# A change to a kernel

A Trainium2 kernel in Tile for eight cores. Each change is traced through the code before it is run; then its result is given, and at the end why.

## The inputs

From the reference program:

~~~python
kernel_name = 'mk_adj_preln_d1_adj_r2_3ef6f4'
~~~

The reference program's inputs, by name, type and shape, before any split over the cores:

~~~text
x: bfloat16 [2048, 512]
adj: bfloat16 [2048, 2048]
L0_gnn_W1: bfloat16 [512, 64]
L0_gnn_W2: bfloat16 [64, 64]
L0_gnn_W3: bfloat16 [512, 64]
L0_gnn_U1_0: bfloat16 [512, 512]
L0_gnn_U1_1: bfloat16 [512, 512]
L0_gnn_U2_0: bfloat16 [512, 512]
L0_gnn_U2_1: bfloat16 [512, 512]
L0_gnn_gamma: bfloat16 [512]
L0_gnn_beta: bfloat16 [512]
~~~

## The kernel

This version passes the check below.

~~~python
import math
from concourse import mybir
from concourse.libnrt import PhysicalAddress, get_dma_mask_from_physical, logical_to_physical_core_id
from concourse.masks import make_identity
F32 = mybir.dt.float32
BF16 = mybir.dt.bfloat16
ALU = mybir.AluOpType
ACTF = mybir.ActivationFunctionType
AX = mybir.AxisListType
N = 2048
D = 512
DA = 64
EPS = 1e-5
NIT = 10
ND = 1408
NA = N - ND
FLOOR = 0.0999 / N
GROUPS = [list(range(8))]
def input_shard_spec():
    rows = (("core_a", "core_b", "hbm"), None)
    return {"x": rows, "adj": rows}
def kernel(tc, ins, outs):
    nc = tc.nc
    x, adj, out = ins["x"], ins["adj"], outs[0]
    V, S, G, T = nc.vector, nc.scalar, nc.gpsimd, nc.tensor
    SYNC = mybir.DependencyInfo(mybir.DependencyClass.Sync, mybir.DependencyReason.DATA)
    E = mybir.EngineType
    with (
        tc.sbuf_pool(name="const", bufs=1) as cp,
        tc.sbuf_pool(name="work", bufs=2) as wp,
        tc.psum_pool(name="psL", bufs=3) as psL,
        tc.psum_pool(name="psT", bufs=2) as psT,
        tc.manual_schedule(engines={E.PE, E.DVE, E.Activation, E.Pool}),
    ):
        def acc_tile(shape):
            return psL.tile(shape, F32, name="pl")
        def tr_tile(shape, dt=BF16):
            return psT.tile(shape, dt, name="pt")
        S.preload_act_table_set("natural_log_exp_and_others")
        warm_src = cp.tile([128, 512], BF16, name="warm_src")
        V.memset(warm_src[:], 0.0)
        x_sb = cp.tile([128, 2, D], BF16, name="x_sb")
        for t in range(2):
            nc.sync.dma_start(out=x_sb[:, t, :], in_=x[t * 128 : (t + 1) * 128, :])
        W1 = cp.tile([128, 4, DA], BF16, name="W1")
        WKQ = cp.tile([128, 4, 2 * DA], BF16, name="WKQ")
        W2 = cp.tile([DA, DA], BF16, name="W2")
        nc.sync.dma_start(out=WKQ[:, :, :DA], in_=ins["L0_gnn_W3"][:, :].rearrange("(k p) m -> p k m", p=128))
        nc.sync.dma_start(out=W1[:], in_=ins["L0_gnn_W1"][:, :].rearrange("(k p) m -> p k m", p=128))
        nc.sync.dma_start(out=W2[:], in_=ins["L0_gnn_W2"][:, :])
        adj_sb = cp.tile([128, 2, N], BF16, name="adj_sb")
        for t in range(2):
            nc.sync.dma_start(out=adj_sb[:, t, :], in_=adj[t * 128 : (t + 1) * 128, :])
        gam = cp.tile([128, D], BF16, name="gam")
        bet = cp.tile([128, D], BF16, name="bet")
        ident = cp.tile([128, 128], BF16, name="ident")
        make_identity(nc, ident[:])
        eps_t = cp.tile([128, 1], F32, name="eps_t")
        G.memset(eps_t[:], EPS)
        ones = cp.tile([128, 1], BF16, name="ones")
        G.memset(ones[:], 1.0)
        tab = cp.tile([128, 2, NIT + 1], F32, name="tab")
        for n in range(NIT):
            G.memset(tab[:, 0, n : n + 1], 0.5 ** (n + 1))
            G.memset(tab[:, 1, n : n + 1], -(0.5 ** (n + 1)))
        G.memset(tab[:, 0, NIT : NIT + 1], 0.5 ** NIT)
        G.memset(tab[:, 1, NIT : NIT + 1], 0.0)
        oF = [cp.tile([128, 7, D], BF16, name="oF%d" % t) for t in range(2)]
        G.memset(oF[0][:], 0.0)
        def warm(src, count, wid=512):
            pt = tr_tile([128, 512], F32)
            for _ in range(count):
                T.matmul(pt[:, :wid], lhsT=src[:, :128], rhs=src[:, :wid], start=True, stop=True)
        def copy(eng, dst, src):
            if eng == "v":
                V.tensor_copy(out=dst, in_=src)
            else:
                S.activation(out=dst, in_=src, func=ACTF.Copy)
        def gather(dst, src, pat):
            with tc.collective(replica_groups=GROUPS, shared_outs=[dst], sems=1) as cc:
                (recv,) = cc.sems
                inc = cc.remote_dma_broadcast_einops(dst, src, remote_sem=recv, repeat=pat)
                cc.wait_inc(recv, inc, acquire=[dst])
        def rstd_of(mv, tag):
            rstd = wp.tile([128, 1], F32, name="rstd_" + tag)
            S.activation(out=rstd[:], in_=mv[:, 1:2], func=ACTF.Ln, bias=eps_t[:], scale=1.0)
            S.activation(out=rstd[:], in_=rstd[:], func=ACTF.Exp, scale=-0.5)
            return rstd
        def stats(src, tag):
            st = wp.tile([128, 6], F32, name="st_" + tag)
            V.bn_stats(out=st[:], in_=src)
            mv = wp.tile([128, 2], F32, name="mv_" + tag)
            V.bn_aggr(out=mv[:], in_=st[:])
            return mv
        warm(warm_src, 9)
        h = cp.tile([128, 2, D], BF16, name="h")
        hT = cp.tile([128, 4, 256], BF16, name="hT")
        w1t = cp.tile([DA, 4, 128], BF16, name="w1t")
        mvs = [stats(x_sb[:, t, :], "a") for t in range(2)]
        rss = [rstd_of(mvs[t], "a") for t in range(2)]
        for t in range(2):
            hn = wp.tile([128, D], BF16, name="hn")
            V.tensor_scalar(out=hn[:], in0=x_sb[:, t, :], scalar1=mvs[t][:, 0:1], scalar2=rss[t][:], op0=ALU.subtract, op1=ALU.mult)
            V.tensor_scalar(out=h[:, t, :], in0=hn[:], scalar1=0.0, scalar2=None, op0=ALU.max)
        pw = tr_tile([DA, 4, 128])
        for k in range(4):
            T.transpose(pw[:, k, :], W1[:, k, :], ident[:])
        copy("s", w1t[:], pw[:])
        def transp(src2, dst, t):
            pt = tr_tile([128, 4, 128])
            for k in range(4):
                T.transpose(pt[:, k, :], src2[:, t, k * 128 : (k + 1) * 128], ident[:])
            return lambda eng: copy(eng, dst[:, :, t * 128 : (t + 1) * 128], pt[:])
        def proj(lo, eng):
            dst = cp.tile([DA, 256], BF16, name="pj%d" % lo)
            pk = acc_tile([DA, 256])
            for k in range(4):
                T.matmul(pk[:], lhsT=WKQ[:, k, lo : lo + DA], rhs=hT[:, k, :], start=(k == 0), stop=(k == 3))
            copy(eng, dst[:], pk[:])
            return dst
        warm(warm_src, 1)
        transp(h, hT, 0)("v")
        warm(warm_src, 1)
        transp(h, hT, 1)("s")
        warm(warm_src, 2)
        kt = proj(0, "v")
        KT0 = cp.tile([DA, 8, 256], BF16, name="KT0")
        gather(KT0[:], kt[:], "R p f -> S p R f")
        pw2 = acc_tile([128, 4, DA])
        for k in range(4):
            T.matmul(pw2[:, k, :], lhsT=w1t[:, k, :], rhs=W2[:], start=True, stop=True)
        copy("v", WKQ[:, :, DA:], pw2[:])
        warm(warm_src, 2)
        qt = proj(DA, "v")
        adjT = cp.tile([128, 16, 256], BF16, name="adjT")
        def adj_block(t, b, eng):
            pt = tr_tile([128, 4, 128])
            for k in range(4):
                j = b * 4 + k
                T.transpose(pt[:, k, :], adj_sb[:, t, j * 128 : (j + 1) * 128], ident[:])
            copy(eng, adjT[:, b * 4 : b * 4 + 4, t * 128 : (t + 1) * 128], pt[:])
        for b, e in enumerate("sv"):
            adj_block(0, b, e)
        warm(warm_src, 3)
        hF = cp.tile([128, 16, D], BF16, name="hF")
        gather(hF[:], h[:], "R p t d -> S p (R t) d")
        G.memset(oF[1][:], 0.0)
        def half_logits(qt, t, rhs):
            pl = acc_tile([128, 1024])
            for b in range(2):
                T.matmul(pl[:, b * 512 : (b + 1) * 512], lhsT=qt[:, t * 128 : (t + 1) * 128], rhs=rhs(b), start=True, stop=True)
            return pl
        class Row:
            def __init__(self, key):
                self.P = cp.tile([128, N], BF16, name="P" + key)
                self.mx = wp.tile([128, 2], F32, name="mx")
                self.nm = wp.tile([128, 1], F32, name="nm")
                self.ss = wp.tile([128, 2], F32, name="ss")
                self.stot = wp.tile([128, 1], F32, name="stot")
                self.w = wp.tile([128, 1], F32, name="w")
                self.fac = wp.tile([128, 2, NIT + 1], F32, name="fac")
                self.df = wp.tile([128, NIT + 1], F32, name="df")
                self.th = wp.tile([128, 1], F32, name="th")
                self.lim = wp.tile([128, 1], F32, name="lim")
                self.half = [None, None]
            def max(self, c):
                return V.reduce_max(out=self.mx[:, c : c + 1], in_=self.half[c][:], axis=AX.X)
            def neg_max(self):
                V.tensor_scalar(out=self.nm[:], in0=self.mx[:, 0:1], scalar1=self.mx[:, 1:2], scalar2=-1.0, op0=ALU.max, op1=ALU.mult)
            def exp(self, c):
                S.activation(out=self.P[:, c * 1024 : (c + 1) * 1024], in_=self.half[c][:], func=ACTF.Exp,
                             bias=self.nm[:], scale=1.0, accum_out=self.ss[:, c : c + 1])
            def total(self):
                G.tensor_tensor(out=self.stot[:], in0=self.ss[:, 0:1], in1=self.ss[:, 1:2], op=ALU.add)
            def start(self):
                S.activation(out=self.w[:], in_=self.stot[:], func=ACTF.Ln, scale=FLOOR)
                S.activation(out=self.th[:], in_=self.w[:], func=ACTF.Exp, scale=0.5)
                S.activation(out=self.fac[:], in_=tab[:], func=ACTF.Exp, scale=self.w[:])
            def factors(self):
                G.tensor_scalar(out=self.lim[:], in0=self.stot[:], scalar1=0.1, scalar2=None, op0=ALU.mult)
                G.tensor_tensor(out=self.df[:], in0=self.fac[:, 1, :], in1=self.fac[:, 0, :], op=ALU.subtract)
            def act(self):
                self.rl = wp.tile([128, 1], F32, name="rl")
                self.sg = wp.tile([128, 1], F32, name="sg")
                ja = wp.tile([128, NA], BF16, name="ja")
                jb = wp.tile([128, NA], BF16, name="jb")
                S.activation(out=ja[:], in_=self.P[:, ND:], func=ACTF.Relu, bias=self.th[:], scale=-1.0, accum_out=self.rl[:])
                S.activation(out=jb[:], in_=self.P[:, ND:], func=ACTF.Sign, bias=self.th[:], scale=-1.0, accum_out=self.sg[:])
                return jb
            def dve(self, cols):
                jv = wp.tile([128, N], BF16, name="jv")
                self.dr = wp.tile([128, 1], F32, name="dr")
                V.scalar_tensor_tensor(out=jv[:, :cols], in0=self.P[:, :cols], scalar=self.th[:], in1=self.P[:, :cols],
                                       op0=ALU.is_lt, op1=ALU.mult, accum_out=self.dr[:])
            def slack(self):
                u = wp.tile([128, 1], F32, name="u")
                G.tensor_scalar(out=u[:], in0=self.sg[:], scalar1=float(NA), scalar2=self.th[:], op0=ALU.add, op1=ALU.mult)
                u2 = wp.tile([128, 1], F32, name="u2")
                G.tensor_scalar(out=u2[:], in0=u[:], scalar1=-0.5, scalar2=self.rl[:], op0=ALU.mult, op1=ALU.add)
                u3 = wp.tile([128, 1], F32, name="u3")
                G.tensor_tensor(out=u3[:], in0=u2[:], in1=self.lim[:], op=ALU.add)
                return u3
            def upd(self, n, room):
                q = wp.tile([128, 1], F32, name="q")
                G.tensor_scalar(out=q[:], in0=self.dr[:], scalar1=room[:], scalar2=self.df[:, n + 1 : n + 2], op0=ALU.is_le, op1=ALU.mult)
                G.tensor_scalar(out=self.th[:], in0=q[:], scalar1=self.fac[:, 0, n + 1 : n + 2], scalar2=self.th[:], op0=ALU.add, op1=ALU.mult)
        class Filler:
            def __init__(self, gen):
                self.gen, self.pend = gen(self), []
            def later(self, d, fn):
                self.pend.append([d, fn])
            def slot(self):
                for p in self.pend:
                    p[0] -= 1
                due = [p for p in self.pend if p[0] <= 0]
                self.pend = [p for p in self.pend if p[0] > 0]
                for p in due:
                    p[1]()
                if self.gen is not None and next(self.gen, 0) == 0:
                    self.gen = None
            def flush(self):
                while self.gen is not None or self.pend:
                    self.slot()
        def step(r, n, fill=None):
            jb = r.act()
            r.dve(ND)
            r.upd(n, r.slack())
            if fill is not None:
                fill.slot()
                if fill.gen is None and n >= NIT - 3:
                    warm(jb, 6)
        def search(rows, fill):
            a, b = rows
            a.dve(N)
            a.upd(0, a.lim)
            b.start()
            b.factors()
            step(a, 1, fill)
            for n in range(NIT - 1):
                step(b, n, fill)
                if n + 2 < NIT:
                    step(a, n + 2, fill)
            fill.flush()
        def mask_chunk(r, A, rw, c):
            sl = slice(c * 512, (c + 1) * 512)
            V.scalar_tensor_tensor(out=A[:, sl], in0=r.P[:, sl], scalar=r.th[:], in1=r.P[:, sl],
                                   op0=ALU.is_ge, op1=ALU.mult, accum_out=rw[:, c : c + 1])
        def inv_sum(rw, key):
            ri = cp.tile([128, 1], F32, name="ri" + key)
            V.reduce_sum(out=rw[:, 4:5], in_=rw[:, 0:4], axis=AX.X)
            V.reciprocal(out=ri[:], in_=rw[:, 4:5])
            return ri
        def col_chunk(A, AT, t, b, eng):
            pt = tr_tile([128, 4, 128])
            for k in range(4):
                j = b * 4 + k
                T.transpose(pt[:, k, :], A[:, j * 128 : (j + 1) * 128], ident[:])
            copy(eng, AT[:, b * 4 : b * 4 + 4, t * 128 : (t + 1) * 128], pt[:])
        def mm(po, AT, t, X, at, js, first=0, last=15):
            for j in js:
                T.matmul(po[:], lhsT=AT[:, j, t * 128 : (t + 1) * 128], rhs=X[:, at(j), :], start=(j == first), stop=(j == last))
        def masked(r, key):
            A = wp.tile([128, N], BF16, name="A")
            rw = wp.tile([128, 5], F32, name="rw")
            for c in range(4):
                mask_chunk(r, A, rw, c)
            return A, inv_sum(rw, key)
        def apply(A, AT, t, po, X, at, engs, mid=(), late=()):
            mul = lambda c: mm(po, AT, t, X, at, range(4 * c, 4 * c + 4))
            col_chunk(A, AT, t, 0, engs[0])
            col_chunk(A, AT, t, 1, engs[1])
            for fn in mid:
                fn()
            mul(0)
            col_chunk(A, AT, t, 2, engs[2])
            mul(1)
            col_chunk(A, AT, t, 3, engs[3])
            mul(2)
            for fn in late:
                fn()
            mul(3)
        at0 = lambda j: j
        at1 = lambda j: (j % 8) * 2 + j // 8
        def prep(r, mk):
            a, b = r
            a.exp(0)
            a.exp(1)
            b.half[1] = mk()
            a.total()
            b.max(1)
            b.neg_max()
            a.start()
            a.factors()
            b.exp(0)
            b.exp(1)
            b.total()
        ra, rb = Row("00"), Row("01")
        k0 = lambda c: (lambda b: KT0[:, 4 * c + 2 * b : 4 * c + 2 * b + 2, :])
        ra.half[0] = half_logits(qt, 0, k0(0))
        ra.half[1] = half_logits(qt, 0, k0(1))
        rb.half[0] = half_logits(qt, 1, k0(0))
        for b in (2, 3):
            adj_block(0, b, "s")
        adj_block(1, 0, "s")
        adj_block(1, 1, "s")
        first = ra.max(0)
        U = {}
        late = []
        for nm in ("U1_1", "U2_1", "U1_0", "U2_0"):
            U[nm] = cp.tile([128, 4, D], BF16, name=nm)
            late.append(nc.sync.dma_start(out=U[nm][:], in_=ins["L0_gnn_" + nm][:, :].rearrange("(k p) m -> p k m", p=128)))
        late.append(nc.sync.dma_start(out=gam[:], in_=ins["L0_gnn_gamma"][:].unsqueeze(0).to_broadcast([128, D])))
        late.append(nc.sync.dma_start(out=bet[:], in_=ins["L0_gnn_beta"][:].unsqueeze(0).to_broadcast([128, D])))
        for i in late:
            tc.add_manual_dep(i.ins, first.ins.name, SYNC, reason="keep the queues free for the key exchange")
        kq = cp.tile([128, 2, 128], BF16, name="kq")
        pks = []
        for t in range(2):
            pk = tr_tile([128, 128], F32)
            for k in range(4):
                T.matmul(pk[:], lhsT=hT[:, k, t * 128 : (t + 1) * 128], rhs=WKQ[:, k, :], start=(k == 0), stop=(k == 3))
            pks.append(pk)
        ra.max(1)
        ra.neg_max()
        for t in range(2):
            copy("v", kq[:, t, :], pks[t][:])
        rb.max(0)
        adj_block(1, 2, "v")
        adj_block(1, 3, "v")
        prep((ra, rb), lambda: half_logits(qt, 1, k0(1)))
        kqF = cp.tile([128, 16, 128], BF16, name="kqF")
        gather(kqF[:], kq[:], "R p t d -> S p (R t) d")
        rs = cp.tile([128, 2], F32, name="rs")
        Xf1 = cp.tile([128, 2, D], BF16, name="Xf1")
        Xf1T = cp.tile([128, 4, 256], BF16, name="Xf1T")
        wv = cp.tile([128, 2, D], BF16, name="wv")
        wF = cp.tile([128, 16, D], BF16, name="wF")
        def scaled(dst, po, sc):
            return lambda: S.activation(out=dst, in_=po[:], func=ACTF.Copy, scale=sc)
        def adj_mm(Xown, Xfull, t, per):
            po = acc_tile([128, D])
            T.matmul(po[:], lhsT=ident[:], rhs=Xown[:, t, :], start=True, stop=False)
            for j in range(0, 16, per):
                mm(po, adjT, t, Xfull, at0, range(j, min(16, j + per)), first=-1)
                yield 1
            return po
        def proj_mm(po, XT, t, Wt, first=True, last=True):
            for k in range(4):
                T.matmul(po[:], lhsT=XT[:, k, t * 128 : (t + 1) * 128], rhs=Wt[:, k, :], start=(first and k == 0), stop=(last and k == 3))
        def fill0(f):
            pr = acc_tile([128, 2])
            for t in range(2):
                for j in range(16):
                    T.matmul(pr[:, t : t + 1], lhsT=adjT[:, j, t * 128 : (t + 1) * 128], rhs=ones[:], start=(j == 0), stop=(j == 15))
            def norm():
                V.tensor_scalar(out=rs[:], in0=pr[:], scalar1=1.0, scalar2=1e-12, op0=ALU.add, op1=ALU.max)
                V.reciprocal(out=rs[:], in_=rs[:])
            f.later(2, norm)
            yield 1
            for t in range(2):
                po = yield from adj_mm(h, hF, t, 4)
                f.later(2, scaled(Xf1[:, t, :], po, rs[:, t : t + 1]))
            e = transp(Xf1, Xf1T, 0)
            f.later(2, lambda e=e: e("v"))
            yield 1
            yield 1
            e = transp(Xf1, Xf1T, 1)
            f.later(2, lambda e=e: e("v"))
            po = acc_tile([128, D])
            proj_mm(po, Xf1T, 0, U["U1_1"])
            f.later(3, lambda po=po: copy("s", wv[:, 0, :], po[:]))
            yield 1
            yield 1
            po = acc_tile([128, D])
            proj_mm(po, Xf1T, 1, U["U1_1"])
            f.later(2, lambda po=po: copy("s", wv[:, 1, :], po[:]))
            yield 1
            yield 1
            f.later(2, lambda: gather(wF[:], wv[:], "R p t d -> S p (R t) d"))
        f0 = Filler(fill0)
        search((ra, rb), f0)
        f0.flush()
        AT0 = cp.tile([128, 16, 256], BF16, name="AT0")
        kt1 = cp.tile([DA, 2, 128], BF16, name="kt1")
        qt1 = cp.tile([DA, 256], BF16, name="qt1")
        KT1 = [cp.tile([DA, 8, 128], BF16, name="KT1%d" % t) for t in range(2)]
        rows0 = (ra, rb)
        ra, rb = Row("10"), Row("11")
        ri0 = [None, None]
        kq1 = [cp.tile([128, 128], BF16, name="kq1%d" % t) for t in range(2)]
        pk = [None, None]
        def kq_cols(t):
            pt = tr_tile([DA, 2, 128])
            T.transpose(pt[:, 0, :], kq1[t][:, :DA], ident[:])
            T.transpose(pt[:, 1, :], kq1[t][:, DA:], ident[:])
            copy("s", kt1[:, t, :], pt[:, 0, :])
            copy("s", qt1[:, t * 128 : (t + 1) * 128], pt[:, 1, :])
            gather(KT1[t][:], kt1[:, t, :], "R p f -> S p R f")
        def scale_kq(t):
            S.activation(out=kq1[t][:], in_=pk[t][:], func=ACTF.Copy, scale=ri0[t][:])
        k1 = lambda t: (lambda b: KT1[t][:, 4 * b : 4 * b + 4, :])
        px = [None, None]
        pk[0] = acc_tile([128, 128])
        A, ri0[0] = masked(rows0[0], "00")
        apply(A, AT0, 0, pk[0], kqF, at0, "ssss", mid=[lambda: step(rows0[1], NIT - 1)])
        scale_kq(0)
        kq_cols(0)
        pk[1] = acc_tile([128, 128])
        A, ri0[1] = masked(rows0[1], "01")
        def early():
            ra.half[0] = half_logits(qt1, 0, k1(0))
        apply(A, AT0, 1, pk[1], kqF, at0, "ssvs", late=[early])
        ra.max(0)
        scale_kq(1)
        kq_cols(1)
        rb.half[0] = half_logits(qt1, 1, k1(0))
        rb.max(0)
        px[0] = tr_tile([128, D], F32)
        mm(px[0], AT0, 0, hF, at0, range(0, 4))
        ra.half[1] = half_logits(qt1, 0, k1(1))
        ra.max(1)
        ra.neg_max()
        mm(px[0], AT0, 0, hF, at0, range(4, 16))
        prep((ra, rb), lambda: half_logits(qt1, 1, k1(1)))
        px[1] = tr_tile([128, D], F32)
        mm(px[1], AT0, 1, hF, at0, range(16))
        base = cp.tile([128, 2, D], F32, name="base")
        xb = cp.tile([128, 2, D], F32, name="xb")
        vv = cp.tile([128, 2, D], BF16, name="vv")
        vF = cp.tile([128, 16, D], BF16, name="vF")
        Xa1 = cp.tile([128, 2, D], BF16, name="Xa1")
        Xa1T = cp.tile([128, 4, 256], BF16, name="Xa1T")
        def fill1(f):
            scaled(Xa1[:, 0, :], px[0], ri0[0][:])()
            yield 1
            scaled(Xa1[:, 1, :], px[1], ri0[1][:])()
            e = transp(Xa1, Xa1T, 0)
            f.later(1, lambda e=e: e("v"))
            yield 1
            e = transp(Xa1, Xa1T, 1)
            f.later(1, lambda e=e: e("v"))
            yield 1
            for t in range(2):
                po = acc_tile([128, D])
                proj_mm(po, Xa1T, t, U["U2_1"])
                f.later(2, lambda po=po, t=t: copy("s", vv[:, t, :], po[:]))
                yield 1
            f.later(2, lambda: gather(vF[:], vv[:], "R p t d -> S p (R t) d"))
            for t in range(2):
                po = acc_tile([128, D])
                T.matmul(po[:], lhsT=ident[:], rhs=h[:, t, :], start=True, stop=False)
                proj_mm(po, Xf1T, t, U["U1_0"], first=False, last=False)
                yield 1
                proj_mm(po, Xa1T, t, U["U2_0"], first=False)
                f.later(2, lambda po=po, t=t: copy("s", base[:, t, :], po[:]))
                yield 1
            for t in range(2):
                po = yield from adj_mm(wv, wF, t, 6)
                f.later(2, lambda po=po, t=t: V.scalar_tensor_tensor(out=base[:, t, :], in0=po[:], scalar=rs[:, t : t + 1], in1=base[:, t, :], op0=ALU.mult, op1=ALU.add))
        f1 = Filler(fill1)
        search((ra, rb), f1)
        f1.flush()
        for t in range(2):
            G.tensor_tensor(out=xb[:, t, :], in0=x_sb[:, t, :], in1=bet[:], op=ALU.add)
        def to_root(cc, t, src):
            for arm in tc.SwitchCoreId([E.Pool], n=128):
                rank = arm.logical % 8
                phys = [logical_to_physical_core_id(arm.logical - rank + r, arm.node_id_4) for r in range(8)]
                mask = [get_dma_mask_from_physical(phys[r], phys[0]) for r in range(8)]
                if rank:
                    root = PhysicalAddress.from_phys(phys[0], node_id=arm.node_id_4)
                    cc.remote_dma(oF[t][:, rank - 1, :], src[:], remote_sem=cc.sems[t], pid=root.pnc, routing_id=root.rid, dma_engine_mask=mask[rank])
                else:
                    cc.wait_entry_barrier(synchronizes=[oF[t][:]])
                    cc.wait_inc(cc.sems[t], sum(bin(m).count("1") for m in mask[1:]), acquire=[oF[t][:]])
        AT1 = cp.tile([128, 16, 256], BF16, name="AT1")
        rows1 = (ra, rb)
        ri1 = [None, None]
        po = [None, None]
        po[0] = acc_tile([128, D])
        A, ri1[0] = masked(ra, "10")
        apply(A, AT1, 0, po[0], vF, at1, "ssss", mid=[lambda: step(rb, NIT - 1)])
        po[1] = acc_tile([128, D])
        A, ri1[1] = masked(rb, "11")
        apply(A, AT1, 1, po[1], vF, at1, "ssss")
        with tc.collective(replica_groups=GROUPS, shared_outs=[o[:] for o in oF], sems=2) as cc:
            for t in range(2):
                y = wp.tile([128, D], F32, name="y")
                V.scalar_tensor_tensor(out=y[:], in0=po[t][:], scalar=ri1[t][:], in1=base[:, t, :], op0=ALU.mult, op1=ALU.add)
                mv = stats(y[:], "b")
                rstd = rstd_of(mv, "b")
                V.scalar_tensor_tensor(out=y[:], in0=y[:], scalar=mv[:, 0:1], in1=gam[:], op0=ALU.subtract, op1=ALU.mult)
                o_sb = cp.tile([128, D], BF16, name="o%d" % t)
                V.scalar_tensor_tensor(out=o_sb[:], in0=y[:], scalar=rstd[:], in1=xb[:, t, :], op0=ALU.mult, op1=ALU.add)
                to_root(cc, t, o_sb)
                rows = out[:, :].rearrange("(r t p) d -> p t r d", t=2, p=128)[:, t]
                nc.sync.dma_start(out=rows[:, 0], in_=o_sb[:])
                nc.sync.dma_start(out=rows[:, 1:], in_=oF[t][:])
~~~

## The check

Each version is built for the chip and then run in the instruction-level simulator with its race detector on. The run must end, and the outputs must be finite and agree with the reference within bounds. A version can fail by a data race, a semaphore race, a deadlock, NaN or inf, wrong values, a read of memory that it has not written, or a refusal by the build. The simulator fills memory that was never written with NaN and refuses most reads of bytes that still belong to an earlier tile. Tile gives a tile its slot at its first write; tiles of one tag take their slots in the order in which the code first writes them, while other ready work may be reordered; a deadlock over slots is found when the kernel is built.

## Change 1, to the kernel above

~~~diff
--- before.py
+++ after.py
@@ -65,10 +65,11 @@
             G.memset(tab[:, 1, n : n + 1], -(0.5 ** (n + 1)))
         G.memset(tab[:, 0, NIT : NIT + 1], 0.5 ** NIT)
         G.memset(tab[:, 1, NIT : NIT + 1], 0.0)
-        oF = [cp.tile([128, 7, D], BF16, name="oF%d" % t) for t in range(2)]
-        G.memset(oF[0][:], 0.0)
+        oF = [[cp.tile([128, m, D], BF16, name="oF%d%d" % (t, m)) for m in (3, 4)] for t in range(2)]
+        for o in oF[0]:
+            G.memset(o[:], 0.0)
         def warm(src, count, wid=512):
-            pt = tr_tile([128, 512], F32)
+            pt = acc_tile([128, 512])
             for _ in range(count):
                 T.matmul(pt[:, :wid], lhsT=src[:, :128], rhs=src[:, :wid], start=True, stop=True)
         def copy(eng, dst, src):
@@ -141,10 +142,11 @@
             copy(eng, adjT[:, b * 4 : b * 4 + 4, t * 128 : (t + 1) * 128], pt[:])
         for b, e in enumerate("sv"):
             adj_block(0, b, e)
-        warm(warm_src, 3)
+        warm(warm_src, 2)
         hF = cp.tile([128, 16, D], BF16, name="hF")
         gather(hF[:], h[:], "R p t d -> S p (R t) d")
-        G.memset(oF[1][:], 0.0)
+        for o in oF[1]:
+            G.memset(o[:], 0.0)
         def half_logits(qt, t, rhs):
             pl = acc_tile([128, 1024])
             for b in range(2):
@@ -208,7 +210,12 @@
             def __init__(self, gen):
                 self.gen, self.pend = gen(self), []
             def later(self, d, fn):
-                self.pend.append([d, fn])
+                p = [d, fn]
+                self.pend.append(p)
+                return p
+            def done(self, p):
+                while any(p is o for o in self.pend):
+                    yield 1
             def slot(self):
                 for p in self.pend:
                     p[0] -= 1
@@ -265,7 +272,7 @@
             for c in range(4):
                 mask_chunk(r, A, rw, c)
             return A, inv_sum(rw, key)
-        def apply(A, AT, t, po, X, at, engs, mid=(), late=()):
+        def apply(A, AT, t, po, X, at, engs, mid=(), late=(), idle=0):
             mul = lambda c: mm(po, AT, t, X, at, range(4 * c, 4 * c + 4))
             col_chunk(A, AT, t, 0, engs[0])
             col_chunk(A, AT, t, 1, engs[1])
@@ -275,6 +282,8 @@
             col_chunk(A, AT, t, 2, engs[2])
             mul(1)
             col_chunk(A, AT, t, 3, engs[3])
+            if idle:
+                warm(warm_src, idle)
             mul(2)
             for fn in late:
                 fn()
@@ -301,8 +310,6 @@
         rb.half[0] = half_logits(qt, 1, k0(0))
         for b in (2, 3):
             adj_block(0, b, "s")
-        adj_block(1, 0, "s")
-        adj_block(1, 1, "s")
         first = ra.max(0)
         U = {}
         late = []
@@ -325,8 +332,8 @@
         for t in range(2):
             copy("v", kq[:, t, :], pks[t][:])
         rb.max(0)
-        adj_block(1, 2, "v")
-        adj_block(1, 3, "v")
+        for b in range(4):
+            adj_block(1, b, "v")
         prep((ra, rb), lambda: half_logits(qt, 1, k0(1)))
         kqF = cp.tile([128, 16, 128], BF16, name="kqF")
         gather(kqF[:], kq[:], "R p t d -> S p (R t) d")
@@ -357,26 +364,24 @@
                 V.reciprocal(out=rs[:], in_=rs[:])
             f.later(2, norm)
             yield 1
-            for t in range(2):
-                po = yield from adj_mm(h, hF, t, 4)
-                f.later(2, scaled(Xf1[:, t, :], po, rs[:, t : t + 1]))
-            e = transp(Xf1, Xf1T, 0)
-            f.later(2, lambda e=e: e("v"))
-            yield 1
-            yield 1
-            e = transp(Xf1, Xf1T, 1)
-            f.later(2, lambda e=e: e("v"))
-            po = acc_tile([128, D])
-            proj_mm(po, Xf1T, 0, U["U1_1"])
-            f.later(3, lambda po=po: copy("s", wv[:, 0, :], po[:]))
-            yield 1
-            yield 1
-            po = acc_tile([128, D])
-            proj_mm(po, Xf1T, 1, U["U1_1"])
-            f.later(2, lambda po=po: copy("s", wv[:, 1, :], po[:]))
-            yield 1
-            yield 1
-            f.later(2, lambda: gather(wF[:], wv[:], "R p t d -> S p (R t) d"))
+            got = []
+            for t in range(2):
+                po = yield from adj_mm(h, hF, t, 6)
+                got.append(f.later(2, scaled(Xf1[:, t, :], po, rs[:, t : t + 1])))
+            turned = []
+            for t in range(2):
+                yield from f.done(got[t])
+                e = transp(Xf1, Xf1T, t)
+                turned.append(f.later(2, lambda e=e: e("v")))
+                yield 1
+            for t in range(2):
+                yield from f.done(turned[t])
+                po = acc_tile([128, D])
+                proj_mm(po, Xf1T, t, U["U1_1"])
+                sent = f.later(2, lambda po=po, t=t: copy("s", wv[:, t, :], po[:]))
+                yield 1
+            yield from f.done(sent)
+            gather(wF[:], wv[:], "R p t d -> S p (R t) d")
         f0 = Filler(fill0)
         search((ra, rb), f0)
         f0.flush()
@@ -389,6 +394,7 @@
         ri0 = [None, None]
         kq1 = [cp.tile([128, 128], BF16, name="kq1%d" % t) for t in range(2)]
         pk = [None, None]
+        xb = cp.tile([128, 2, D], F32, name="xb")
         def kq_cols(t):
             pt = tr_tile([DA, 2, 128])
             T.transpose(pt[:, 0, :], kq1[t][:, :DA], ident[:])
@@ -402,9 +408,11 @@
         px = [None, None]
         pk[0] = acc_tile([128, 128])
         A, ri0[0] = masked(rows0[0], "00")
-        apply(A, AT0, 0, pk[0], kqF, at0, "ssss", mid=[lambda: step(rows0[1], NIT - 1)])
+        apply(A, AT0, 0, pk[0], kqF, at0, "ssss", mid=[lambda: step(rows0[1], NIT - 1)], idle=5)
+        warm(warm_src, 4)
         scale_kq(0)
         kq_cols(0)
+        warm(warm_src, 2)
         pk[1] = acc_tile([128, 128])
         A, ri0[1] = masked(rows0[1], "01")
         def early():
@@ -412,7 +420,10 @@
         apply(A, AT0, 1, pk[1], kqF, at0, "ssvs", late=[early])
         ra.max(0)
         scale_kq(1)
+        warm(warm_src, 2)
         kq_cols(1)
+        for t in range(2):
+            G.tensor_tensor(out=xb[:, t, :], in0=x_sb[:, t, :], in1=bet[:], op=ALU.add)
         rb.half[0] = half_logits(qt1, 1, k1(0))
         rb.max(0)
         px[0] = tr_tile([128, D], F32)
@@ -425,27 +436,25 @@
         px[1] = tr_tile([128, D], F32)
         mm(px[1], AT0, 1, hF, at0, range(16))
         base = cp.tile([128, 2, D], F32, name="base")
-        xb = cp.tile([128, 2, D], F32, name="xb")
         vv = cp.tile([128, 2, D], BF16, name="vv")
         vF = cp.tile([128, 16, D], BF16, name="vF")
         Xa1 = cp.tile([128, 2, D], BF16, name="Xa1")
         Xa1T = cp.tile([128, 4, 256], BF16, name="Xa1T")
         def fill1(f):
-            scaled(Xa1[:, 0, :], px[0], ri0[0][:])()
-            yield 1
-            scaled(Xa1[:, 1, :], px[1], ri0[1][:])()
-            e = transp(Xa1, Xa1T, 0)
-            f.later(1, lambda e=e: e("v"))
-            yield 1
-            e = transp(Xa1, Xa1T, 1)
-            f.later(1, lambda e=e: e("v"))
-            yield 1
-            for t in range(2):
+            turned = []
+            for t in range(2):
+                scaled(Xa1[:, t, :], px[t], ri0[t][:])()
+                e = transp(Xa1, Xa1T, t)
+                turned.append(f.later(1, lambda e=e: e("v")))
+                yield 1
+            for t in range(2):
+                yield from f.done(turned[t])
                 po = acc_tile([128, D])
                 proj_mm(po, Xa1T, t, U["U2_1"])
-                f.later(2, lambda po=po, t=t: copy("s", vv[:, t, :], po[:]))
-                yield 1
-            f.later(2, lambda: gather(vF[:], vv[:], "R p t d -> S p (R t) d"))
+                sent = f.later(2, lambda po=po, t=t: copy("s", vv[:, t, :], po[:]))
+                yield 1
+            yield from f.done(sent)
+            gather(vF[:], vv[:], "R p t d -> S p (R t) d")
             for t in range(2):
                 po = acc_tile([128, D])
                 T.matmul(po[:], lhsT=ident[:], rhs=h[:, t, :], start=True, stop=False)
@@ -460,8 +469,6 @@
         f1 = Filler(fill1)
         search((ra, rb), f1)
         f1.flush()
-        for t in range(2):
-            G.tensor_tensor(out=xb[:, t, :], in0=x_sb[:, t, :], in1=bet[:], op=ALU.add)
         def to_root(cc, t, src):
             for arm in tc.SwitchCoreId([E.Pool], n=128):
                 rank = arm.logical % 8
@@ -469,10 +476,12 @@
                 mask = [get_dma_mask_from_physical(phys[r], phys[0]) for r in range(8)]
                 if rank:
                     root = PhysicalAddress.from_phys(phys[0], node_id=arm.node_id_4)
-                    cc.remote_dma(oF[t][:, rank - 1, :], src[:], remote_sem=cc.sems[t], pid=root.pnc, routing_id=root.rid, dma_engine_mask=mask[rank])
+                    cc.remote_dma(oF[t][rank > 3][:, (rank - 1) % 3 if rank < 4 else rank - 4, :], src[:], remote_sem=cc.sems[2 * t + (rank > 3)], pid=root.pnc, routing_id=root.rid, dma_engine_mask=mask[rank])
                 else:
-                    cc.wait_entry_barrier(synchronizes=[oF[t][:]])
-                    cc.wait_inc(cc.sems[t], sum(bin(m).count("1") for m in mask[1:]), acquire=[oF[t][:]])
+                    cc.wait_entry_barrier(synchronizes=[o[:] for o in oF[t]])
+                    for g in range(2):
+                        sl = slice(1, 4) if g == 0 else slice(4, 8)
+                        cc.wait_inc(cc.sems[2 * t + g], sum(bin(m).count("1") for m in mask[sl]), acquire=[oF[t][g][:]])
         AT1 = cp.tile([128, 16, 256], BF16, name="AT1")
         rows1 = (ra, rb)
         ri1 = [None, None]
@@ -483,7 +492,7 @@
         po[1] = acc_tile([128, D])
         A, ri1[1] = masked(rb, "11")
         apply(A, AT1, 1, po[1], vF, at1, "ssss")
-        with tc.collective(replica_groups=GROUPS, shared_outs=[o[:] for o in oF], sems=2) as cc:
+        with tc.collective(replica_groups=GROUPS, shared_outs=[o[:] for p in oF for o in p], sems=4) as cc:
             for t in range(2):
                 y = wp.tile([128, D], F32, name="y")
                 V.scalar_tensor_tensor(out=y[:], in0=po[t][:], scalar=ri1[t][:], in1=base[:, t, :], op0=ALU.mult, op1=ALU.add)
@@ -495,4 +504,5 @@
                 to_root(cc, t, o_sb)
                 rows = out[:, :].rearrange("(r t p) d -> p t r d", t=2, p=128)[:, t]
                 nc.sync.dma_start(out=rows[:, 0], in_=o_sb[:])
-                nc.sync.dma_start(out=rows[:, 1:], in_=oF[t][:])
+                nc.sync.dma_start(out=rows[:, 1:4], in_=oF[t][0][:])
+                nc.sync.dma_start(out=rows[:, 4:], in_=oF[t][1][:])
~~~

### Trace

1. The diff in order.
- `oF`: two 7-row tiles become 3- and 4-row tiles per half, all memset by Pool.
- `warm`: moves from tag `pt` (psT, 2 slots) to `pl` (psL, 3 slots).
- One warm count goes from 3 to 2.
- `Filler.later` returns its record, and `done` is added.
- `apply` gains `idle`, a warm between `mul(1)` and `mul(2)`.
- `adj_block(1, 0..3)` are all copied by VectorE after `rb.max(0)`.
- `fill0` and `fill1` are reordered around `done`, and their gathers are issued inside the generator.
- `xb` moves before the second search.
- Warms are added around `kq_cols`.
- `to_root` uses four semaphores, and the root waits in two groups.
- Two output DMAs replace one for rows 1 to 7.

2. `oF` indices. Ranks 1, 2, 3 give `rank > 3` False and `(rank - 1) % 3` = 0, 1, 2 in the 3-row tile. Ranks 4, 5, 6, 7 give True and `rank - 4` = 0 to 3 in the 4-row tile. Output `rows[:, 1:4]` takes three rows and `rows[:, 4:]` four, so row r receives rank r. Names are oF03, oF04, oF13, oF14, all distinct. Total bytes stay 7·512·2 = 7168 per half.

3. Semaphores. Senders use `cc.sems[2 * t + (rank > 3)]`, indices 0 to 3, with `sems=4`. The root waits on `2 * t + g` for the popcounts of `mask[1:4]` or `mask[4:8]`, which are exactly the senders of that index. Could one group's wait be met by the other's increments? No: each group and half has its own semaphore, and the wait is for its full sum. The `acquire` names the same tile the group fills, before the SyncE DMA reads it.

4. Could a remote write hit a tile still being memset? All four tiles are in `shared_outs`, all are memset by Pool well before the collective, and the root's `wait_entry_barrier` names both tiles of the half. On other ranks the output DMA reads zeros from the memset, so those bytes are written.

5. psL size: the largest `pl` tile is [128,1024] F32, 4096 bytes, two banks. Three slots take six banks and psT two, eight in all. A [128,512] warm fits a slot. The warm's only accessor is TensorE, so its slot frees once its matmuls finish, with no reader needed.

6. First phase on psL. Warms and projections alternate; each `pk` or `pw2` is drained by a copy emitted right after its matmuls. Then `ra.half[0]`, `ra.half[1]`, `rb.half[0]` fill three slots. Is any `pl` tile first written while these are held, before their release? Between them and `prep` only `adj_block` and `pks` appear, both psT. `rb.half[1]` is requested after `a.exp(0)` and `a.exp(1)`, which free two slots.

7. psT there. `pks` holds both slots until the two VectorE copies into `kq`. The moved `adj_block(1, 0)` transposes wait for the first of those copies; the copies wait only on `pks` matmuls, earlier on TensorE, and the row maxima, earlier on VectorE. `rb.max(0)` needs `rb.half[0]`, also earlier. No cycle. `adjT` columns for t=1 are written before `fill0` reads them.

8. `done` mechanics. `slot` decrements, removes due records from `pend`, runs them, then resumes the generator. Record objects survive the list rebuild, so `p is o` works. When `done` ends, the function has already been emitted. `yield 1` differs from the end value 0, so the generator is not dropped early.

9. `fill0` by slots:
- 1: `pr`, norm due 3.
- 2, 3, 4: adjacency for t=0, js 0–5, 6–11, 12–15.
- 5: `scaled` due 7; t=1 runs at 5, 6, 7.
- 8: second `scaled` due 10; transpose 0, copy due 10.
- 9: waits.
- 10: both run; transpose 1, due 12.
- 11: projection 0, due 13.
- 12: projection 1, due 14.
- 14: `wv[:, 1]` is copied, then the gather.

Norm at 3 precedes the scale at 7. `wv[:, 0]` was copied at 13, so `done(sent)` covers both halves. Every transpose follows its `Xf1` write in emission, and every projection follows its `Xf1T` copy. psL holds at most `po0` and `po1` around slots 5–7, with `pr` gone at 3. `stop` falls at j = 15 in the last block.

10. Search slot numbering: a's step n is slot 2n−1, b's step n is 2n+2, 18 slots. `fill0` ends at 14, so its tail warms find free psL slots.

11. Layer transition. `pk[0]` holds one slot; the idle warm and the 4-matmul warm take the others, freeing themselves. Does the warm's `start=True` clear the `pk[0]` group's bits mid-accumulation? The Trainium skill's PSUM page says a first matmul clears only its own 2 KiB bank in written quadrants; live tiles have separate slots of two banks, so `pk[0]` keeps its bits. `pk[1]` and `ra.half[0]` follow; `scale_kq(1)` is emitted before its warm, and the third slot is free anyway. After it, `rb.half[0]` and `ra.half[1]` join `ra.half[0]`: three. The fourth half follows `a.exp(0)`.

12. `xb`: Pool reads `x_sb` and `bet`. `bet` is written by a DMA emitted in the `late` list, and `x_sb` is never rewritten. SBUF operands, same operation as before, legal for GpSimd. The later reader is the final VectorE add.

13. `fill1`: `px[0]` and `px[1]` occupy both psT slots. Slot 1 emits the scale of `px[0]`, then a transpose needing a psT slot; the scale frees it. Slot 2 copies that transpose, scales `px[1]`, transposes. Slot 3: copy 1, projection 0, due 5. Slot 4: projection 1, due 6. Slot 6: `vv[:, 1]`, gather, base 0 begins (6–7, copy due 9); base 1 at 8–9, due 11. Adjacency t=0 at 10–12, due 15; t=1 at 13–15, due 18. Could psL be exhausted by the warms from slot 16? The generator ends at 16, so only the last `po` is held while a warm rotates over the other two. `base` copies at 9 and 11 precede the adds at 15 and 18.

14. No fault followed through. The riskiest new accesses are the warms sharing psL with long-held accumulators and logits; they close on three slots against at most two held tiles at each warm, with `scale_kq` emitted before the last. The split root receive closes on one semaphore per half and group. The forecast is that the version passes; the collective builder's handling of the two waits per half is not printed.

Verdict before the run: it passes the check (chance of passing: 90 in 100).

### Result

The version passed the check.

## Why change 1 passed

A near version read memory that it had not written, or went out of bounds:

~~~text
concourse.bass_interp.WorkerFailure: Worker process crashed during simulation: 3 (exit code 1), 4 (exit code 1), 5 (exit code 1), 6 (exit code 1), 7 (exit code 1)
Worker 3 raised RuntimeError: Attempt to read data for sbuf tensor Xf1T_388 (id: 66) accessed memory that's uninitialized
(The other workers' errors are in this exception's `raised`, and on stderr.)
~~~

From that version to this one (the hunks that bear on the fault; one other is left out):

~~~diff
--- before.py
+++ after.py
@@ -211,5 +211,10 @@
                 self.gen, self.pend = gen(self), []
             def later(self, d, fn):
-                self.pend.append([d, fn])
+                p = [d, fn]
+                self.pend.append(p)
+                return p
+            def done(self, p):
+                while any(p is o for o in self.pend):
+                    yield 1
             def slot(self):
                 for p in self.pend:
@@ -360,24 +365,22 @@
             f.later(2, norm)
             yield 1
+            got = []
             for t in range(2):
                 po = yield from adj_mm(h, hF, t, 6)
-                f.later(2, scaled(Xf1[:, t, :], po, rs[:, t : t + 1]))
-            yield 1
-            e = transp(Xf1, Xf1T, 0)
-            f.later(2, lambda e=e: e("v"))
-            yield 1
-            e = transp(Xf1, Xf1T, 1)
-            f.later(2, lambda e=e: e("v"))
-            po = acc_tile([128, D])
-            proj_mm(po, Xf1T, 0, U["U1_1"])
-            f.later(3, lambda po=po: copy("s", wv[:, 0, :], po[:]))
-            yield 1
-            yield 1
-            po = acc_tile([128, D])
-            proj_mm(po, Xf1T, 1, U["U1_1"])
-            f.later(2, lambda po=po: copy("s", wv[:, 1, :], po[:]))
-            yield 1
-            yield 1
-            f.later(2, lambda: gather(wF[:], wv[:], "R p t d -> S p (R t) d"))
+                got.append(f.later(2, scaled(Xf1[:, t, :], po, rs[:, t : t + 1])))
+            turned = []
+            for t in range(2):
+                yield from f.done(got[t])
+                e = transp(Xf1, Xf1T, t)
+                turned.append(f.later(2, lambda e=e: e("v")))
+                yield 1
+            for t in range(2):
+                yield from f.done(turned[t])
+                po = acc_tile([128, D])
+                proj_mm(po, Xf1T, t, U["U1_1"])
+                sent = f.later(2, lambda po=po, t=t: copy("s", wv[:, t, :], po[:]))
+                yield 1
+            yield from f.done(sent)
+            gather(wF[:], wv[:], "R p t d -> S p (R t) d")
         f0 = Filler(fill0)
         search((ra, rb), f0)
~~~

The riskiest place is `fill0`. `proj_mm` reads `Xf1T` on TensorE, but the copy that writes it is only queued by `f.later(2, ...)`, and a read emitted ahead of its write is not made to wait for it. With `per` = 6, each `adj_mm` takes three slots instead of the old four.

The near version trusted counted yields. Its second `adj_mm` returns in slot 8, the first transpose is emitted in slot 9, and its copy is due in slot 11. Yet `proj_mm(po, Xf1T, 0, U["U1_1"])` is emitted in slot 10, right after the second transpose, because only one `yield 1` separates the two transposes. The message says a read of `Xf1T_388` met uninitialized memory; it does not name the instruction, but this `proj_mm` is the only read of `Xf1T` emitted ahead of its write: the second projection falls in slot 12, behind the second copy. The kernel before the change had two yields there, so the first copy was emitted in the slot of the first projection, ahead of it.

Here `yield from f.done(turned[t])` holds the projection until the record has left `pend`, and `slot` runs due functions before it resumes the generator. The first copy falls in slot 10 and the projection in slot 11; the second copy and projection both fall in slot 12, copy first. The rule comes from the printed code and the message.

On a chip. No chip run of this version is shown, and a pass in the simulator leaves that open.

The trace in hindsight. The forecast was right. Step 9 decided it, with step 8 supplying the mechanism: `done` ends only after the queued function has been emitted. Recounted, its slots hold: `scaled` at 7 and 10, copies at 10 and 12, projections at 11 and 12, gather at 14. Step 13's slots for `fill1` hold as well, ending at 16 of 18. Step 14 left open how the collective builder treats two waits per half. The pass settles that for the simulator, and it fits the rule that `wait_inc` holds no engine by default and later accesses to the `acquire` tile wait for the count.

To carry over. When a filler that counts slots gets a larger block size or fewer yields, recount for each deferred copy the slot that emits it and the slot of its first reader, or check that a completion test such as `done` stands between the two.
